# A change to a kernel

A Trainium2 kernel in raw Bass. Each change is traced through the code before it is run; then its result is given, and at the end why.

## The inputs

From the reference program:

~~~python
kernel_name = 'mk_conv_attn_hybrid_d2_conv_nchw512_r4_e4db18'
~~~

The reference program's inputs, by name, type and shape:

~~~text
x: float32 [16, 128, 32, 32]
L0_conv_gamma: float32 [1]
L0_conv_beta: float32 [1]
L1_attn_Wq: float32 [128, 128]
L1_attn_Wk: float32 [128, 128]
L1_attn_Wv: float32 [128, 128]
L1_attn_Wo: float32 [128, 128]
L1_attn_bo: float32 [128]
L1_ffn_gate_w: float32 [4, 128]
L1_ffn_thr_w: float32 [1, 128]
L1_ffn_fc1_w: float32 [4, 128, 128]
L1_ffn_lora_A: float32 [4, 128, 16]
L1_ffn_lora_B: float32 [4, 16, 128]
L1_ffn_fc2_w: float32 [4, 128, 128]
~~~

## The kernel

This version passes the check below. Parts that the changes do not touch are left out, as marked.

~~~python
import math
from contextlib import ExitStack
import concourse.bass as bass
from concourse import mybir
F32 = mybir.dt.float32
BF16 = mybir.dt.bfloat16
ALU = mybir.AluOpType
ACT = mybir.ActivationFunctionType
AX = mybir.AxisListType
P = 128
B = 16
# ... lines 12 to 17 stand in the diff
EPS_LOG = 1e-8
GROUP = 4
EPS_GN = 1e-5
TINY = 1e-30
TINY_LOG = 1e-18
SQUARINGS = 7
TAYLOR = [1.0 / math.factorial(n) for n in range(7)]
QUADS = B // 4
class Memory:
    pass
class Count:
    def __init__(self, sem, base=0):
        self.sem, self.base, self.n = sem, base, 0
    def up(self, ins, by=1):
        self.n += by
        ins.then_inc(self.sem, by)
        return self.value()
    def value(self):
        return self.base + self.n
def chained(eng, count, ins):
    hold(eng, count.sem, count.up(ins))
def hold(eng, sem, value):
    eng.wait_ge(sem, value)
    eng.sem_inc(Passed.sem, 1)
class Passed:
    sem = None
def refine_root(nc, eng, sem, at, root, of, spare):
    nc.vector.reciprocal(spare, root).then_inc(sem, 1)
    eng.wait_ge(sem, at + 1)
    nc.vector.tensor_tensor(spare, spare, of, ALU.mult).then_inc(sem, 1)
# ... lines 48 to 52 left out
def constants(nc, mem):
    with ExitStack() as ctx:
        filled = ctx.enter_context(nc.semaphore("filled"))
        block = ctx.enter_context(nc.Block())
        @block.gpsimd
        def _(pool):
            nc.gpsimd.memset(mem.ident[:], 0.0).then_inc(filled, 1)
# ... lines 60 to 67 left out
            nc.gpsimd.affine_select(out=mem.ident[:], in_=mem.ident[:], compare_op=ALU.not_equal, fill=1.0,
# ... lines 69 to 80 left out
def column_norms(nc, mem, sems, base):
    squares_ready, squares_used, norms_summed = sems
    def act_part(act, source_ready, ready_at, norms_ready):
        for c in range(4):
# ... lines 85 to 87 left out
            nc.scalar.activation(mem.product[c % 2][:, :].rearrange("p (m n) -> p m n", m=4),
                                 mem.even[:, 4 * c:4 * c + 4, :], ACT.Square).then_inc(squares_ready, 1)
# ... lines 90 to 92 left out
    def collect(act, c, norms_ready):
        act.wait_ge(norms_summed, base * 4 + c + 1)
        nc.scalar.activation(mem.weights[:, c // 2, 0, 4 * (c % 2):4 * (c % 2) + 4, :],
                             mem.dots[c % 2][:, 0:4 * S].rearrange("p (m j) -> p m j", m=4),
                             ACT.Copy).then_inc(norms_ready, 1)
    def pe_part(pe, norms_ready, ready_base):
        for c in range(4):
# ... lines 100 to 102 left out
            sq = mem.product[c % 2][:, :].rearrange("p (mj r) -> p mj r", r=S)
            for r in range(S):
                last = nc.tensor.matmul(mem.dots[c % 2][:, 0:4 * S], mem.ident[:], sq[:, :, r],
# ... lines 106 to 108 left out
def normalise(nc, mem, x_dram):
    with ExitStack() as ctx:
        def sem(name):
            return ctx.enter_context(nc.semaphore(name))
        loaded, step, act_done, pe_done = sem("x_loaded"), sem("prep_step"), sem("prep_act"), sem("prep_pe")
# ... lines 114 to 116 left out
        sums = ctx.enter_context(nc.sbuf_tensor("sums", [P, 4, B], F32))
        ps = mem.dots[0]
        block = ctx.enter_context(nc.Block())
        tr = "p m (c r) -> p m r c"
        @block.sync
        def _(sp):
            sp.dma_start(mem.odd[:], x_dram).then_inc(loaded, 16)
# ... lines 124 to 132 left out
        def _(act):
            act.wait_ge(step, 2)
            scratch = mem.work[:].rearrange("p s (m n) -> p (s m) n", n=N)
            for m in range(B):
                if m >= 12:
                    act.wait_ge(squared, m - 11)
                nc.scalar.activation(scratch[:, m % 12, :], mem.even[:, m, :], ACT.Square,
# ... lines 140 to 147 left out
        def _(dve):
            dve.wait_ge(loaded, 16)
            nc.vector.tensor_reduce(sums[:, 0, :], mem.odd[:], AX.X, ALU.add).then_inc(step, 1)
            dve.wait_ge(pe_done, 1)
            nc.vector.tensor_tensor(mem.even[:], mem.odd[:],
# ... lines 153 to 155 left out
            nc.vector.tensor_tensor(mem.odd[:].rearrange("p m (r c) -> p m r c", r=S),
                                    mem.even[:].rearrange("p m (r c) -> p m r c", r=S),
                                    mem.even[:].rearrange(tr, c=S), ALU.add).then_inc(step, 1)
# ... lines 159 to 166 left out
            nc.vector.tensor_tensor(mem.even[:], mem.odd[:],
# ... lines 168 to 170 left out
            for h in range(2):
                last = nc.vector.tensor_reduce(sums[:, 2, HB * h:HB * h + HB], mem.weights[:, h, 0], AX.X, ALU.add)
# ... lines 173 to 176 left out
            diag = mem.even[:, :, 0:N:S + 1]
            nc.vector.tensor_tensor(diag, diag, mem.shift[:].rearrange("p (m n) -> p m n", n=1).broadcast_to([P, B, S]),
                                    ALU.add).then_inc(step, 1)
def jacobi(nc, mem):
    with ExitStack() as ctx:
        def sem(name):
            return ctx.enter_context(nc.semaphore(name))
        def small(name, *shape):
            return ctx.enter_context(nc.sbuf_tensor(name, [P, 2] + list(shape), F32))
        twice_dot = small("twice_dot", HB, PAIRS)
        weighed = small("weighed", HB, 2, PAIRS)
        cross = small("cross", HB, PAIRS)
        gap = small("gap", HB, PAIRS)
        radicand = small("radicand", HB, PAIRS)
        root = small("root", HB, PAIRS)
        gap_abs = small("gap_abs", HB, PAIRS)
        gap_sign = small("gap_sign", 2, HB, PAIRS)
        inverse = small("inverse", HB, PAIRS)
        ratio = small("ratio", 2, HB, PAIRS)
        coef = small("coef", HB, 2, PAIRS)
        secant = small("secant", HB, PAIRS)
        cosine = small("cosine", HB, PAIRS)
        moved = small("moved", 2, HB, S)
        scale = small("scale", HB, S)
        prod_ready = [sem(f"prod_ready{h}") for h in range(2)]
        dots_done = [sem(f"dots_done{h}") for h in range(2)]
        dot_read = [sem(f"dot_read{h}") for h in range(2)]
        cross_ready = [sem(f"cross_ready{h}") for h in range(2)]
        gap_ready = [sem(f"gap_ready{h}") for h in range(2)]
        root_ready = [sem(f"root_ready{h}") for h in range(2)]
        sum_ready = [sem(f"sum_ready{h}") for h in range(2)]
        inverse_ready = [sem(f"inverse_ready{h}") for h in range(2)]
        act_step = sem("act_step")
        coef_ready = [sem(f"coef_ready{h}") for h in range(2)]
        sec_ready = [sem(f"sec_ready{h}") for h in range(2)]
# ... lines 212 to 217 stand in the diff
        scale_ready = sem("scale_ready")
        scaled = sem("scaled")
        norms_ready = sem("norms_ready")
        norm_sems = (sem("squares_ready"), None, sem("norms_summed"))
        dve_step, pool_step = sem("dve_step"), sem("pool_step")
        DVE_STEPS, POOL_STEPS, ACT_STEPS = 8, 22, 6
        def columns(buf, h):
            return buf[:, HB * h:HB * h + HB, :].rearrange("p m (j r) -> p m j r", r=S)
        def paired(buf, h):
            return buf[:, HB * h:HB * h + HB, :].rearrange("p m (s j r) -> p m s j r", s=2, r=S)
        def swapped(t):
            return t[:, :, ::-1]
        def over_sides(t):
            return t.rearrange("p m (s j) -> p m s j", s=1).broadcast_to([P, HB, 2, PAIRS])
        def twice(t):
            return t.rearrange("p m (s j) -> p s m j", s=1).broadcast_to([P, 2, HB, PAIRS])
        def places(src, dst):
            inner = dst[:, :, 2:S - 2]
# ... lines 236 to 256 stand in the diff
                        ins = nc.vector.tensor_tensor(to, a, b, ALU.add)
                        if n < 2:
                            step.up(ins)
# ... lines 260 to 266 stand in the diff
                    products(h, mem.even)
                with dve.Fori(0, ROUNDS // 2) as i:
                    round_(k0 + i * 2, mem.even, mem.odd)
                    round_(k0 + i * 2 + 1, mem.odd, mem.even)
# ... lines 271 to 276 stand in the diff
                                             lambda: nc.vector.tensor_tensor(w[:, h, 1], w[:, h, 1], moved[:, h, 0], ALU.mult))):
                        ins().then_inc(left_over, 1)
                        dve.wait_ge(left_over, sw * 6 + h * 3 + n + 1)
                    sb = scale[:, h].rearrange("p m (j r) -> p m j r", r=1).broadcast_to([P, HB, S, S])
                    nc.vector.tensor_tensor(columns(mem.even, h), columns(mem.odd, h), sb, ALU.mult).then_inc(scaled, 1)
                dve.wait_ge(scaled, sw * 2 + 2)
# ... lines 283 to 303 stand in the diff
                    nc.scalar.activation(gap_abs[:, h], gap[:, h], ACT.Abs)
                    nc.scalar.activation(gap_sign[:, h, 1], gap[:, h], ACT.Sign, bias=mem.tiny[:])
                    nc.scalar.activation(gap_sign[:, h, 0], gap[:, h], ACT.Sign, scale=-1.0, bias=mem.minus_tiny[:])
                    act.wait_ge(dots_done[h], k + 1)
                    nc.scalar.activation(twice_dot[:, h].rearrange("p m j -> p (m j)"), mem.dots[h][:, 0:P], ACT.Copy,
                                         scale=2.0).then_inc(dot_read[h], 1)
                    act.wait_ge(cross_ready[h], k + 1)
                    chained(act, step, nc.scalar.activation(root[:, h], radicand[:, h], ACT.Ln, bias=mem.tiny_log[:]))
                    nc.scalar.activation(root[:, h], root[:, h], ACT.Exp, scale=0.5).then_inc(root_ready[h], 1)
                    act.wait_ge(sum_ready[h], k + 1)
                    chained(act, step, nc.scalar.activation(inverse[:, h], root[:, h], ACT.Ln))
                    nc.scalar.activation(inverse[:, h], inverse[:, h], ACT.Exp, scale=-1.0).then_inc(inverse_ready[h], 1)
# ... lines 316 to 333 stand in the diff
                    act.wait_ge(scale_log, sw * 2 + h + 1)
                    nc.scalar.activation(scale[:, h], scale[:, h], ACT.Exp, scale=0.5).then_inc(scale_ready, 1)
                column_norms(nc, mem, norm_sems, sw)[0](act, scaled, (sw * 2 + 1, sw * 2 + 2), norms_ready)
        @block.gpsimd
        def _(pool):
            def round_(k):
                step = Count(pool_step, k * POOL_STEPS)
                for h in range(2):
                    w = mem.weights[:, h, 1].rearrange("p m (s j) -> p m s j", s=2)
                    norm = mem.weights[:, h, 0].rearrange("p m (s j) -> p m s j", s=2)
                    chained(pool, step, nc.gpsimd.tensor_tensor(gap[:, h], norm[:, :, 1], norm[:, :, 0], ALU.subtract))
                    nc.gpsimd.tensor_tensor(radicand[:, h], gap[:, h], gap[:, h], ALU.mult).then_inc(gap_ready[h], 1)
                    hold(pool, dot_read[h], k + 1)
                    chained(pool, step, nc.gpsimd.tensor_tensor(weighed[:, h], swapped(w), over_sides(twice_dot[:, h]),
                                                                ALU.mult))
                    chained(pool, step, nc.gpsimd.tensor_tensor(cross[:, h], weighed[:, h, :, 0], weighed[:, h, :, 1],
                                                                ALU.mult))
                    nc.gpsimd.tensor_tensor(radicand[:, h], radicand[:, h], cross[:, h], ALU.add).then_inc(cross_ready[h], 1)
                    hold(pool, root_ready[h], k + 1)
                    nc.gpsimd.tensor_tensor(root[:, h], root[:, h], gap_abs[:, h], ALU.add).then_inc(sum_ready[h], 1)
                    hold(pool, inverse_ready[h], k + 1)
                    chained(pool, step, nc.gpsimd.tensor_tensor(ratio[:, h], twice(inverse[:, h]), gap_sign[:, h], ALU.mult))
                    by_pair = ratio[:, h].rearrange("p s m j -> p m s j")
                    nc.gpsimd.tensor_tensor(coef[:, h], weighed[:, h], by_pair, ALU.mult).then_inc(coef_ready[h], 1)
                    hold(pool, coef_ready[h], k + 1)
                    chained(pool, step, nc.gpsimd.tensor_tensor(secant[:, h], coef[:, h, :, 0], coef[:, h, :, 1], ALU.mult))
                    nc.gpsimd.tensor_tensor(secant[:, h], mem.one[:], secant[:, h], ALU.subtract).then_inc(sec_ready[h], 1)
                    mv = moved[:, h].rearrange("p k m (s j) -> p k m s j", s=2)
                    chained(pool, step, nc.gpsimd.tensor_tensor(cross[:, h], cross[:, h], mem.half[:], ALU.mult))
                    chained(pool, step, nc.gpsimd.tensor_tensor(mv[:, 0], over_sides(cross[:, h]), by_pair, ALU.mult))
                    step.up(nc.gpsimd.tensor_tensor(mv[:, 0], mv[:, 0], norm, ALU.add))
                    hold(pool, cos_ready[h], k + 1)
                    chained(pool, step, nc.gpsimd.tensor_tensor(secant[:, h], secant[:, h], cosine[:, h], ALU.mult))
                    chained(pool, step, nc.gpsimd.tensor_tensor(secant[:, h], mem.two[:], secant[:, h], ALU.subtract))
                    chained(pool, step, nc.gpsimd.tensor_tensor(cosine[:, h], cosine[:, h], secant[:, h], ALU.mult))
                    nc.gpsimd.tensor_tensor(mv[:, 1], w, over_sides(cosine[:, h]), ALU.mult).then_inc(moved_ready[h], 1)
                    hold(pool, weights_ready[h], k + 1)
            for h in range(2):
                nc.gpsimd.memset(mem.weights[:, h, 1], 1.0).then_inc(ones_ready, 1)
            pool.wait_ge(ones_ready, 2)
            with pool.Fori(0, SWEEPS) as sw:
                with pool.Fori(0, ROUNDS) as i:
                    round_(sw * ROUNDS + i)
                hold(pool, left_over, sw * 6 + 6)
                hold(pool, norms_ready, sw * 4 + 4)
def logarithm(nc, mem):
    with ExitStack() as ctx:
        def sem(name):
            return ctx.enter_context(nc.semaphore(name))
        def per_column(name):
            return ctx.enter_context(nc.sbuf_tensor(name, [P, 2, HB, S], F32))
        true_square, true_length, hat_length = (per_column(n) for n in ("true_square", "true_length", "hat_length"))
        height, root_height, spare = (per_column(n) for n in ("height", "root_height", "log_spare"))
        factor = ctx.enter_context(nc.sbuf_tensor("factor", [P, B, S], F32))
        banks = mem.banks
        spectrum, step = sem("spectrum"), sem("log_step")
# ... lines 390 to 392 left out
        stage = mem.product[0].rearrange("p (r q j) -> p r q j", q=4, j=S)
        tcol = mem.work[:, 1].rearrange("p (k r) -> p k r", r=S)
        logs = mem.odd[:].rearrange("p (a b) n -> p a (b n)", a=QUADS)
        hat_square, left_over = mem.weights[:, :, 0], mem.weights[:, :, 1]
        fac2 = factor[:].rearrange("p (h m) c -> p h m c", h=2)
        block = ctx.enter_context(nc.Block())
        @block.scalar
        def _(act):
# ... lines 401 to 407 left out
            with act.Fori(0, QUADS) as g:
                for b in range(8):
                    act.wait_ge(turned, g * 8 + b + 1)
                    nc.scalar.activation(tcol[:, :, 4 * b:4 * b + 4],
                                         banks[b % 4][:].rearrange("p (r k) -> p k r", r=4), ACT.Copy).then_inc(turned_out, 1)
                for b in range(0, 8, 2):
                    act.wait_ge(formed, g * 8 + b + 1)
                    nc.scalar.activation(logs[:, g, 512 * b:512 * b + 512], banks[4 + b % 4][:], ACT.Copy)\
                        .then_inc(formed_out[0], 1)
        @block.vector
        def _(dve):
# ... lines 419 to 422 left out
            sh = mem.shift[:].rearrange("p (h m n) -> p h m n", h=2, n=1).broadcast_to([P, 2, HB, S])
# ... lines 424 to 433 left out
            with dve.Fori(0, QUADS) as g:
                fb = factor[:, bass.ds(g * 4, 4), :].rearrange("p q (j r) -> p q j r", r=1).broadcast_to([P, 4, S, S])
                src = mem.even[:, bass.ds(g * 4, 4), :].rearrange("p q (j r) -> p q j r", r=S)
                nc.vector.tensor_tensor(stage.rearrange("p r q j -> p q j r"), src, fb, ALU.mult).then_inc(staged, 1)
# ... lines 438 to 442 left out
            nc.vector.tensor_reduce(factor[:, 0, :], mem.odd[:].rearrange("p a (b n) -> p n (a b)", n=S), AX.X,
                                    ALU.add).then_inc(summed, 1)
        @block.tensor
        def _(pe):
            with pe.Fori(0, QUADS) as g:
                hold(pe, staged, g + 1)
                for b in range(8):
                    if b >= 4:
                        hold(pe, turned_out, g * 8 + b - 3)
                    for r in range(4):
                        last = nc.tensor.matmul(banks[b % 4][:, P * r:P * r + P],
                                                stage[:, 4 * b + r].rearrange("p q j -> p (q j)"), mem.ident[:],
# ... lines 455 to 469 left out
def quad_products(nc, bank, left, right, first):
    for k in range(16):
        for q in range(4):
            rows = slice(S * q, S * q + S)
            last = nc.tensor.matmul(bank[rows, S * k:S * k + S], left[rows, first + k, :], right[rows, first + k, :],
                                    start=True, stop=True)
    return last
def exponential(nc, mem, gamma_dram, beta_dram):
    TM = 32
# ... lines 479 to 481 left out
    with ExitStack() as ctx:
        def sem(name):
            return ctx.enter_context(nc.semaphore(name))
        def tile(name):
            return ctx.enter_context(nc.sbuf_tensor(name, [P, TM, S], F32))
        a1, a2, a3, low, high = (tile(n) for n in ("a1", "a2", "a3", "low", "high"))
        power = [tile("power0"), tile("power1")]
        scal = ctx.enter_context(nc.sbuf_tensor("scal", [P, 4], F32))
        offset = ctx.enter_context(nc.sbuf_tensor("offset", [P, S], F32))
        eye = ctx.enter_context(nc.sbuf_tensor("eye", [P, 2, S], F32))
        loaded, step, eyes = sem("gb_loaded"), sem("exp_step"), sem("eyes")
# ... lines 493 to 495 left out
        banks = mem.banks
        logs = mem.odd[:].rearrange("p m n -> p (m n)")
        block = ctx.enter_context(nc.Block())
# ... lines 499 to 506 left out
        def _(pool):
            for n, v in enumerate((c[0], c[3])):
# ... lines 509 to 511 left out
            for k, v in enumerate((c[0], c[3])):
# ... lines 513 to 518 left out
        def _(dve):
# ... lines 520 to 529 left out
            with dve.Fori(0, TILES) as t:
# ... lines 531 to 535 left out
                chained(dve, k, nc.vector.scalar_tensor_tensor(high[:], a1[:], c[4], over(eye[:, 1]), ALU.mult, ALU.add))
                dve.wait_ge(copied, t * (2 * STEPS) + 2)
                nc.vector.scalar_tensor_tensor(low[:], a2[:], c[2], low[:], ALU.mult, ALU.add)
                chained(dve, k, nc.vector.scalar_tensor_tensor(high[:], a2[:], c[5], high[:], ALU.mult, ALU.add))
# ... lines 540 to 547 left out
        def _(act):
            with act.Fori(0, TILES) as t:
                for n in range(STEPS):
# ... lines 551 to 553 left out
                    for g in range(2):
                        act.wait_ge(product_done, t * (2 * STEPS) + 2 * n + g + 1)
                        src = banks[2 * (n % 4) + g][:]
# ... lines 557 to 560 left out
                        nc.scalar.activation(out, src, ACT.Copy).then_inc(copied, 1 if n != 1 or g == 0 else 1)
# ... lines 562 to 566 left out
        def _(pe):
            with pe.Fori(0, TILES) as t:
                for n in range(STEPS):
                    left, right = {0: (a1, a1), 1: (a1, a2), 2: (a3, high)}.get(n, (power[(n - 1) % 2],) * 2)
                    for g in range(2):
                        if n == 0:
                            hold(pe, a_ready, t + 1)
                        elif n == 2:
# ... lines 575 to 578 left out
def back_to_channels(nc, mem, x_dram):
    with ExitStack() as ctx:
        def sem(name):
            return ctx.enter_context(nc.semaphore(name))
        loaded, staged, turned, added = sem("x_again"), sem("back_staged"), sem("back_turned"), sem("back_added")
        stage = [mem.work[:, n].rearrange("p (c k) -> p c k", k=P) for n in range(2)]
        powers = mem.odd[:].rearrange("p (g b) n -> p g (b n)", g=QUADS)
        banks = mem.banks
        block = ctx.enter_context(nc.Block())
        @block.sync
        def _(sp):
            sp.dma_start(mem.even[:], x_dram).then_inc(loaded, 16)
# ... lines 591 to 594 left out
        def _(act):
            with act.Fori(0, QUADS) as g:
                nc.scalar.activation(stage[0].rearrange("p c k -> p k c"),
                                     powers[:, g, :].rearrange("p (k c) -> p k c", c=S), ACT.Copy).then_inc(staged, 1)
                act.wait_ge(turned, g * 8 + 8)
        @block.tensor
        def _(pe):
            with pe.Fori(0, QUADS) as g:
                hold(pe, staged, g + 1)
                for b in range(8):
                    if b >= 4:
                        hold(pe, added, g * 8 + b - 3)
                    for n in range(4):
                        last = nc.tensor.matmul(banks[b % 4][:, P * n:P * n + P], stage[0][:, 4 * b + n, :], mem.ident[:],
# ... lines 609 to 612 left out
        def _(dve):
            dve.wait_ge(loaded, 16)
            with dve.Fori(0, QUADS) as g:
                for b in range(8):
                    dve.wait_ge(turned, g * 8 + b + 1)
                    d = mem.even[:, bass.ds(g * 4, 4), :].rearrange("p q (r c) -> p q r c", c=S)[:, :, :, 4 * b:4 * b + 4]
# ... lines 619 to 621 left out
HEADS = 8
DH = P // HEADS
SLOT = 32
GROUPS = 2
QB = N // 2
# ... lines 627 to 640 left out
class Tiles:
    def __init__(self, sb):
# ... lines 643 to 656 left out
        self.ident = sb("w_ident", [P, P], BF16)
# ... lines 658 to 690 left out
def load_weights(nc, mem, w, dram):
    with ExitStack() as ctx:
        def sem(name):
            return ctx.enter_context(nc.semaphore(name))
        cleared, loaded, turned, copied, selected = (sem(n) for n in ("w_cleared", "w_loaded", "w_turned", "w_copied",
                                                                      "w_selected"))
        gates = ctx.enter_context(nc.sbuf_tensor("gates", [EXPERTS + 1, P], F32))
# ... lines 698 to 700 left out
        banks = mem.banks
        DMAS = 3 + 8 + 1 + 1 + 1 + 1 + 1 + 4 + 1
        block = ctx.enter_context(nc.Block())
        pads = (w.wo[:], w.lora_a[:], lora_bt, w.select[:], w.stack_q[:], w.stack_k[:])
        @block.gpsimd
        def _(pool):
# ... lines 707 to 720 left out
            for stack, parts in ((w.stack_q, PARTS_Q), (w.stack_k, PARTS_K)):
                for term, part in enumerate(parts):
                    to = stack[:, :, part, DH * term:DH * term + DH]
                    nc.gpsimd.affine_select(out=to, in_=to, compare_op=ALU.not_equal, fill=1.0, base=0,
# ... lines 725 to 727 left out
            nc.gpsimd.tensor_copy(w.ident[:], mem.ident[:]).then_inc(selected, 1)
# ... lines 729 to 750 left out
        def _(pe):
            pe.wait_ge(loaded, 16 * DMAS)
            for e in range(EXPERTS):
                nc.tensor.matmul(banks[0][:, P * e:P * e + P], fc1[:, e, :], mem.ident[:], start=True, stop=True)
                nc.tensor.matmul(banks[1][:, P * e:P * e + P], fc2[:, e, :], mem.ident[:], start=True, stop=True)
                nc.tensor.matmul(banks[2][:, RANK * e:RANK * e + RANK], lora_b[:, e, :], mem.ident[0:RANK, 0:RANK],
                                 start=True, stop=True)
            nc.tensor.matmul(banks[3][:, 0:EXPERTS + 1], gates[:], mem.ident[0:EXPERTS + 1, 0:EXPERTS + 1],
# ... lines 759 to 834 left out
def image_pass(nc, mem, w, s, out_dram, general):
    banks = mem.banks
    first = B if general else 0
    def tokens(b):
        return mem.even[:, bass.ds(b - first, 1), :].rearrange("p m n -> p (m n)")
    def norm_pe(pe, n, source):
# ... lines 841 to 849 left out
        for t in range(KT):
            last = nc.tensor.matmul(banks[t // 4][:, P * (t % 4):P * (t % 4) + P],
                                    w.root_wide[:, t, :], mem.ident[:], start=True, stop=True)
# ... lines 853 to 881 left out
    def project_pe(pe, b):
# ... lines 883 to 892 left out
        for c in range(CHUNKS):
            which, h, k = c // 16, c // 2 % HEADS, c % 2
# ... lines 895 to 902 left out
            stack = (w.stack_q, w.stack_k)[which]
            for part in range(3):
                last = nc.tensor.matmul(banks[STACK_BANKS[c % 4]][0:DEPTH, :], stack[:, h, part, :],
                                        w.parts[:, which, part, QB * k:QB * k + QB], start=(part == 0), stop=(part == 2))
# ... lines 907 to 911 left out
    def part_of(c, part):
        return w.parts[:, c // 2, part, QB * (c % 2):QB * (c % 2) + QB]
    def stack_to(c):
        which, h, k = c // 16, c // 2 % HEADS, c % 2
        return (w.q, w.k)[which][0:DEPTH, h, QB * k:QB * k + QB]
    def factor_of(c):
        return float(DH) ** -0.5 if c < 2 else 1.0
    def project_act(act, b):
        for c in range(4):
            act.wait_ge(s.projected, b * 3 + c // 2 + 1)
            nc.scalar.activation(part_of(c, 0), banks[c][:], ACT.Copy, scale=factor_of(c)).then_inc(s.first_parts, 1)
        for c in range(4):
            act.wait_ge(s.first_rests, b * 4 + c + 1)
            nc.scalar.activation(part_of(c, 1), rests(c), ACT.Copy).then_inc(s.second_parts, 1)
        act.wait_ge(s.projected, b * 3 + 3)
        for n in range(2):
            last = nc.scalar.activation(w.v[:, 4 * n:4 * n + 4, :, 0:DH],
                                        banks[4 + n][:].rearrange("p (t h d) -> p t h d", t=4, d=DH), ACT.Copy)
        last.then_inc(s.v_out, 1)
        for c in range(0, CHUNKS, 2):
            act.wait_ge(s.stacked, b * CHUNKS + c + 1)
            nc.scalar.activation(stack_to(c), banks[STACK_BANKS[c % 4]][0:DEPTH, :], ACT.Copy).then_inc(s.stack_out_act, 1)
# ... lines 934 to 944 left out
    def slot(j):
        return slice(SLOT * j, SLOT * j + SLOT)
# ... lines 947 to 956 left out
    def fast_pe(pe, b):
        base = b * UNITS
        for u in range(UNITS + 1):
            for i in range(16):
                if u < UNITS:
# ... lines 962 to 964 left out
                    elif i == 0 and u >= 1:
# ... lines 966 to 986 left out
            if u < UNITS:
                hold(pe, s.max_spread, base + u + 1)
                for i in range(16):
                    t, j = i // 4, i % 4
                    last = nc.tensor.matmul(banks[j][DEPTH:DEPTH + SHIFT_ROWS, P * t:P * t + P], w.shift[:, i, :],
                                            w.ident[:], start=True, stop=True)
# ... lines 993 to 1005 left out
    def finish_act(act, n, done, done_at):
        act.wait_ge(done, done_at)
        nc.scalar.activation(w.o[:], banks[7][:], ACT.Copy).then_inc(s.gathered, 1)
# ... lines 1009 to 1030 left out
    def shift_act(act, b, u):
        g, qb = where(u)
        act.wait_ge(s.max_turned, b * UNITS + u + 1)
        for j in range(4):
            last = nc.scalar.activation(w.q[DEPTH:DEPTH + SHIFT_ROWS, 4 * g + j, QB * qb:QB * qb + QB],
                                        banks[j][DEPTH:DEPTH + SHIFT_ROWS, :], ACT.Copy)
        last.then_inc(s.shifted, 1)
    def fast_dve(dve, b):
        for u in range(UNITS):
# ... lines 1040 to 1047 left out
            chained(dve, k, nc.vector.tensor_reduce(w.top[:], w.best[:, :, :, 0], AX.X, ALU.max))
            rest, part = w.minus, w.shift
            chained(dve, k, nc.vector.tensor_scalar(rest[:, 0], w.top[:], -1.0, None, ALU.mult))
            chained(dve, k, nc.vector.tensor_copy(part[:, :, 0], rest[:, 0]))
            chained(dve, k, nc.vector.tensor_tensor(rest[:, 1], rest[:, 0], part[:, :, 0], ALU.subtract))
            chained(dve, k, nc.vector.tensor_copy(part[:, :, 1], rest[:, 1]))
            nc.vector.tensor_tensor(part[:, :, 2], rest[:, 1], part[:, :, 1], ALU.subtract).then_inc(s.max_spread, 1)
            chained(dve, k, nc.vector.tensor_reduce(w.eighth[:], w.best[:, :, :, 7], AX.X, ALU.max))
            k.up(nc.vector.tensor_tensor(w.eighth[:], w.eighth[:], w.top[:], ALU.subtract))
            chained(dve, k, nc.vector.tensor_scalar(w.top[:], w.top[:], -MARGIN, None, ALU.add))
            k.up(nc.vector.scalar_tensor_tensor(w.widest[:, 0], w.eighth[:], MARGIN, w.widest[:, 0], ALU.add, ALU.max))
            near = w.best[:].rearrange("p i o e -> p i (o e)")
            chained(dve, k, nc.vector.tensor_tensor(near, near, w.top[:].rearrange("p (i n) -> p i n", n=1)
                                                    .broadcast_to([P, 16, 8 * OCTANTS]), ALU.is_gt))
            chained(dve, k, nc.vector.tensor_reduce(w.eighth[:], near, AX.X, ALU.add))
            chained(dve, k, nc.vector.scalar_tensor_tensor(w.widest[:, 1], w.eighth[:], -float(TOPK), w.widest[:, 1],
# ... lines 1064 to 1067 left out
    def general_pe(pe, b):
        for u in range(UNITS):
            g, _ = where(u)
            for i in range(16):
                n = 16 * u + i
                if n >= 2:
                    hold(pe, s.g_copied, (b - first) * 64 + n - 1)
                score_pe(pe, b, u, i, None)
                hold(pe, s.g_masked, (b - first) * 64 + n + 1)
                if n >= 1:
                    hold(pe, s.g_turned_out, (b - first) * 64 + n)
                for kt in range(KT):
                    last = nc.tensor.matmul(banks[4 + kt // 4][:, P * (kt % 4):P * (kt % 4) + P],
                                            w.masked[:, P * kt:P * kt + P], mem.ident[:], start=True, stop=True)
                last.then_inc(s.g_turned, 1)
                hold(pe, s.g_turned_out, (b - first) * 64 + n + 1)
# ... lines 1084 to 1091 left out
    def general_act(act, b):
        for u in range(UNITS):
            for i in range(16):
                n = 16 * u + i
                act.wait_ge(s.scored, b * 64 + n + 1)
                for k in range(2):
                    last = nc.scalar.activation(w.scores[:, QB * k:QB * k + QB], banks[2 * (i % 2) + k][:], ACT.Copy)
                last.then_inc(s.g_copied, 1)
                act.wait_ge(s.g_ranked, (b - first) * 64 + n + 1)
                nc.scalar.activation(w.masked, w.scores, ACT.Exp, bias=w.minus_top[:]).then_inc(s.g_exp, 1)
                act.wait_ge(s.g_turned, (b - first) * 64 + n + 1)
                if n >= 1:
                    act.wait_ge(s.g_pv, (b - first) * 64 + n)
                for k in range(2):
                    last = nc.scalar.activation(w.turned[:, 4 * k:4 * k + 4, :].rearrange("p k n -> p (k n)"),
                                                banks[4 + k][:], ACT.Copy)
# ... lines 1108 to 1110 left out
            finish_act(act, b * UNITS + u, s.g_pv, (b - first) * 64 + 16 * u + 16)
    def general_dve(dve, b):
        for u in range(UNITS):
            for i in range(16):
                n = 16 * u + i
                hold(dve, s.g_copied, (b - first) * 64 + n + 1)
                k = Count(s.rank_steps, ((b - first) * 64 + n) * 8)
                source = w.scores
                for r in range(TOPK // 8):
                    chained(dve, k, nc.vector.max(w.eight[:, r, :], source))
                    chained(dve, k, nc.vector.match_replace(w.rest, w.eight[:, r, :], source, NEGATIVE))
                    source = w.rest
                nc.vector.tensor_scalar(w.minus_top[:], w.eight[:, 0, 0:1], -1.0, None, ALU.mult).then_inc(s.g_ranked, 1)
                dve.wait_ge(s.g_exp, (b - first) * 64 + n + 1)
# ... lines 1125 to 1134 left out
    def join_dve(dve, b):
        dve.wait_ge(s.joined, b + 1)
        with_b(dve, b)
        for k in range(2):
            part = slice(QB * k, QB * k + QB)
            last = nc.vector.scalar_tensor_tensor(w.t[:, part], banks[4 + k][:], w.bo[:], tokens(b)[:, part],
# ... lines 1141 to 1144 left out
    def experts_pe(pe, b):
# ... lines 1146 to 1167 left out
        for t in range(KT):
            last = nc.tensor.matmul(banks[6 + t // 4][0:LORA, P * (t % 4):P * (t % 4) + P], w.gate_wide[:, t, :],
                                    mem.ident[:], start=True, stop=True)
# ... lines 1171 to 1175 left out
    def experts_act(act, b):
# ... lines 1177 to 1183 left out
        for k in range(2):
            act.wait_ge(s.low, b * 2 + k + 1)
            last = nc.scalar.activation(w.low[:, k, :], banks[4 + k][0:LORA, :], ACT.Copy)
        last.then_inc(s.low_out, 1)
    GATE_STEPS = 13
    def experts_dve(dve, b):
# ... lines 1190 to 1197 left out
        chained(dve, k, nc.vector.tensor_reduce(w.gate_sum[:], logits, AX.X, ALU.max))
        chained(dve, k, nc.vector.tensor_tensor(gate, logits, over(w.gate_sum[:]), ALU.subtract))
# ... lines 1200 to 1204 left out
        chained(dve, k, nc.vector.tensor_reduce(w.gate_sum[:], gate, AX.X, ALU.add))
        k.up(nc.vector.reciprocal(w.threshold[:], w.threshold[:]))
        chained(dve, k, nc.vector.reciprocal(w.gate_sum[:], w.gate_sum[:]))
        chained(dve, k, nc.vector.tensor_tensor(gate, gate, over(w.gate_sum[:]), ALU.mult))
        chained(dve, k, nc.vector.tensor_tensor(gate, gate, over(w.threshold[:]), ALU.subtract))
        chained(dve, k, nc.vector.tensor_scalar(gate, gate, 0.0, None, ALU.max))
        chained(dve, k, nc.vector.tensor_reduce(w.gate_sum[:], gate, AX.X, ALU.add))
        chained(dve, k, nc.vector.scalar_tensor_tensor(w.gate_sum[:], w.gate_sum[:], 0.0, w.gate_sum[:], ALU.is_equal,
                                                       ALU.add))
        chained(dve, k, nc.vector.reciprocal(w.gate_sum[:], w.gate_sum[:]))
# ... lines 1215 to 1225 left out
        for n in range(2):
            part = slice(QB * n, QB * n + QB)
            last = nc.vector.tensor_tensor(w.t[:, part], w.t[:, part], banks[n][:], ALU.add)
# ... lines 1229 to 1251 left out
    def sp_image(sp, b):
        sp.wait_ge(s.finished, b + 1)
        sp.dma_start(out_dram[:, bass.ds(b - first, 1), :], w.t[:].rearrange("p (m n) -> p m n", m=1)).then_inc(s.stored, 16)
    return pe_image, act_image, dve_image, sp_image
def attention_and_experts(nc, mem, w, out_dram):
    with ExitStack() as ctx:
        s = PassSemaphores(lambda name: ctx.enter_context(nc.semaphore(name)))
        usual, general = (image_pass(nc, mem, w, s, out_dram, which) for which in (False, True))
        widest_ready, widest_turned, flag_ready = (ctx.enter_context(nc.semaphore(n)) for n in
                                                   ("widest_ready", "widest_turned", "flag_ready"))
        block = ctx.enter_context(nc.Block())
        def once(eng, n):
            with eng.Fori(0, B) as b:
                usual[n](eng, b)
        def again(eng, n):
            eng.wait_ge(flag_ready, 1)
            flag = eng.value_load(mem.flag[0:1, 0:1], min_val=0, max_val=1)
            with eng.If(flag > 0):
                with eng.Fori(B, 2 * B) as b:
# ... lines 1271 to 1274 left out
        def _(pe):
            once(pe, 0)
            pe.wait_ge(widest_ready, 1)
            nc.tensor.matmul(mem.banks[0][0:1, 0:P], w.top[:, 0:1], mem.ident[:], start=True, stop=True)\
# ... lines 1279 to 1296 left out
        def _(sp):
            sp.sem_inc(s.stored, 16)
            once(sp, 3)
            sp.wait_ge(s.stored, 16 * (B + 1))
            again(sp, 3)
def hybrid_kernel(nc, dram, out):
    x_dram = dram["x"].rearrange("b c h w -> c b (h w)")
    out_dram = out.rearrange("b c h w -> c b (h w)")
    with ExitStack() as ctx:
        mem = Memory()
        def sb(name, shape, dtype=F32):
            return ctx.enter_context(nc.sbuf_tensor(name, shape, dtype))
        mem.flag = ctx.enter_context(nc.sbuf_tensor("flag", [1, 1], mybir.dt.int32))
        mem.ident = sb("ident", [P, P])
        mem.group = sb("group", [P, P])
        mem.quad_mean = sb("quad_mean", [P, P])
        mem.tiny = sb("tiny", [P, 1])
        mem.eps_gn = sb("eps_gn", [P, 1])
        mem.minus_tiny, mem.tiny_log = sb("minus_tiny", [P, 1]), sb("tiny_log", [P, 1])
# ... lines 1316 to 1322 stand in the diff
        with ExitStack() as first:
            mem.odd = first.enter_context(nc.sbuf_tensor("odd", [P, B, N], F32))
            with ExitStack() as spectral:
                mem.weights = spectral.enter_context(nc.sbuf_tensor("weights", [P, 2, 2, HB, S], F32))
                mem.work = spectral.enter_context(nc.sbuf_tensor("work", [P, 3, HB * PAIRS * S], F32))
                mem.product = [mem.work[:, 0], mem.work[:, 2]]
                normalise(nc, mem, x_dram)
                jacobi(nc, mem)
                logarithm(nc, mem)
            exponential(nc, mem, dram["gamma"], dram["beta"])
            mem.work = first.enter_context(nc.sbuf_tensor("work2", [P, 2, HB * PAIRS * S], F32))
            back_to_channels(nc, mem, x_dram)
        w = Tiles(sb)
        load_weights(nc, mem, w, dram)
        attention_and_experts(nc, mem, w, out_dram)
INPUTS = dict(x="x", gamma="L0_conv_gamma", beta="L0_conv_beta", wq="L1_attn_Wq", wk="L1_attn_Wk", wv="L1_attn_Wv",
              wo="L1_attn_Wo", bo="L1_attn_bo", gate="L1_ffn_gate_w", thr="L1_ffn_thr_w", fc1="L1_ffn_fc1_w",
              lora_a="L1_ffn_lora_A", lora_b="L1_ffn_lora_B", fc2="L1_ffn_fc2_w")
def kernel(**inputs):
    import numpy as np
# ... lines 1343 to 1353 left out
~~~

## The check

Each version is built for the chip and then run in the instruction-level simulator with its race detector on. The run must end, and the outputs must be finite and agree with the reference within bounds. A version can fail by a data race, a semaphore race, a deadlock, NaN or inf, wrong values, a read of memory that it has not written, or a refusal by the build. The simulator fills memory that was never written with NaN and refuses most reads of bytes that still belong to an earlier tile.

## Change 1, to the kernel above

~~~diff
--- before.py
+++ after.py
@@ -12,6 +12,7 @@
 S = 32
 N = S * S
 HB = B // 2
+BY_PE = 2
 PAIRS = S // 2
 ROUNDS = S - 1
 SWEEPS = 6
@@ -212,6 +213,9 @@
         cos_ready = [sem(f"cos_ready{h}") for h in range(2)]
         moved_ready = [sem(f"moved_ready{h}") for h in range(2)]
         weights_ready = [sem(f"weights_ready{h}") for h in range(2)]
+        part_ready = [sem(f"part_ready{h}") for h in range(2)]
+        rotated_ready = [sem(f"rotated_ready{h}") for h in range(2)]
+        rotated_out = [sem(f"rotated_out{h}") for h in range(2)]
         ones_ready = sem("ones_ready")
         left_over = sem("left_over")
         scale_log = sem("scale_log")
@@ -236,21 +240,38 @@
             return [(inner, src[:, :, :, 1:PAIRS - 1]), (dst[:, :, 0:2], src[:, :, :, 0]),
                     (dst[:, :, S - 1:S - 3:-1], src[:, :, :, PAIRS - 1])]
         block = ctx.enter_context(nc.Block())
+        mine, others = slice(0, HB - BY_PE), slice(HB - BY_PE, HB)
+        rotated = mem.psum[:, 2:2 + 2 * BY_PE, :].rearrange("p (m s) (j r) -> p m s j r", s=2, r=S)
+        def partners(h):
+            part = (mem.work[:, 0:2] if h == 0 else mem.work[:, 2:0:-1])
+            return part.rearrange("p s (m j r) -> p m s j r", m=HB, r=S)
         @block.vector
         def _(dve):
-            def products(h, buf):
+            def products(h, buf, put_at=None):
                 g = paired(buf, h)
-                nc.vector.tensor_tensor(mem.product[h][:, :].rearrange("p (m j r) -> p m j r", m=HB, r=S),
-                                        g[:, :, 0], g[:, :, 1], ALU.mult).then_inc(prod_ready[h], 1)
+                product = mem.product[h][:, :].rearrange("p (m j r) -> p m j r", m=HB, r=S)
+                for which in (mine, others):
+                    if which is others and put_at is not None:
+                        dve.wait_ge(rotated_out[h], put_at)
+                    nc.vector.tensor_tensor(product[:, which], g[:, which, 0], g[:, which, 1], ALU.mult)\
+                        .then_inc(prod_ready[h], 1)
             def round_(k, src, dst, last=False):
                 step = Count(dve_step, k * DVE_STEPS)
                 for h in range(2):
-                    part = (mem.work[:, 0:2] if h == 0 else mem.work[:, 2:0:-1])
-                    part = part.rearrange("p s (m j r) -> p m s j r", m=HB, r=S)
+                    part = partners(h)
                     dve.wait_ge(coef_ready[h], k + 1)
                     cb = coef[:, h].rearrange("p m s (j r) -> p m s j r", r=1).broadcast_to([P, HB, 2, PAIRS, S])
-                    chained(dve, step, nc.vector.tensor_tensor(part, swapped(paired(src, h)), cb, ALU.mult))
-                    g, d = paired(src, h), columns(dst, h)
+                    partner = swapped(paired(src, h))
+                    for which in ((mine, others) if last else (others, mine)):
+                        if which is others and last and h == 1:
+                            dve.wait_ge(rotated_out[0], k + 1)
+                        ins = nc.vector.tensor_tensor(part[:, which], partner[:, which], cb[:, which], ALU.mult)
+                        if which is others:
+                            ins.then_inc(part_ready[h], 1)
+                        else:
+                            chained(dve, step, ins)
+                    part = part[:, mine]
+                    g, d = paired(src, h)[:, mine], columns(dst, h)[:, mine]
                     for n, ((to, a), (_, b)) in enumerate(zip(places(g, d), places(part, d))):
                         if n == 0:
                             to = to.rearrange("p m (s j) r -> p m s j r", s=2)
@@ -260,7 +281,7 @@
                         else:
                             chained(dve, step, ins)
                     if not last:
-                        products(h, dst)
+                        products(h, dst, k + 1)
             with dve.Fori(0, SWEEPS) as sw:
                 k0 = sw * ROUNDS
                 for h in range(2):
@@ -271,6 +292,7 @@
                 round_(k0 + ROUNDS - 1, mem.even, mem.odd, last=True)
                 w = mem.weights
                 for h in range(2):
+                    dve.wait_ge(rotated_out[h], (sw + 1) * ROUNDS)
                     dve.wait_ge(scale_ready, sw * 2 + h + 1)
                     for n, ins in enumerate((lambda: nc.vector.tensor_tensor(moved[:, h, 0], scale[:, h], scale[:, h], ALU.mult),
                                              lambda: nc.vector.reciprocal(moved[:, h, 0], moved[:, h, 0]),
@@ -283,21 +305,46 @@
                 dve.wait_ge(norms_ready, sw * 4 + 4)
         @block.tensor
         def _(pe):
-            def round_(k):
-                for h in range(2):
-                    hold(pe, prod_ready[h], k + 1)
-                    pr = mem.product[h][:, :].rearrange("p (mj r) -> p mj r", r=S)
-                    for r in range(S):
-                        last = nc.tensor.matmul(mem.dots[h][:, 0:P], mem.ident[:], pr[:, :, r],
-                                                start=(r == 0), stop=(r == S - 1))
-                    last.then_inc(dots_done[h], 1)
+            def dots(k, h):
+                hold(pe, prod_ready[h], (k + 1) * 2)
+                pr = mem.product[h][:, :].rearrange("p (mj r) -> p mj r", r=S)
+                for r in range(S):
+                    last = nc.tensor.matmul(mem.dots[h][:, 0:P], mem.ident[:], pr[:, :, r],
+                                            start=(r == 0), stop=(r == S - 1))
+                last.then_inc(dots_done[h], 1)
+            def rotate(k, h, src):
+                hold(pe, part_ready[h], k + 1)
+                for m in range(HB - BY_PE, HB):
+                    for side in range(2):
+                        to = mem.banks[2 + 2 * (m - HB + BY_PE) + side]
+                        for n, of in enumerate((paired(src, h), partners(h))):
+                            last = nc.tensor.matmul(to, mem.ident[:], of[:, m, side].rearrange("p j r -> p (j r)"),
+                                                    start=(n == 0), stop=(n == 1))
+                last.then_inc(rotated_ready[h], 1)
+            def round_(k, src, before):
+                dots(k, 0)
+                if before is not None:
+                    rotate(k - 1, 1, before)
+                dots(k, 1)
+                rotate(k, 0, src)
             with pe.Fori(0, SWEEPS) as sw:
-                with pe.Fori(0, ROUNDS) as i:
-                    round_(sw * ROUNDS + i)
+                k0 = sw * ROUNDS
+                round_(k0, mem.even, None)
+                with pe.Fori(0, ROUNDS // 2) as i:
+                    round_(k0 + i * 2 + 1, mem.odd, mem.even)
+                    round_(k0 + i * 2 + 2, mem.even, mem.odd)
+                rotate(k0 + ROUNDS - 1, 1, mem.even)
                 column_norms(nc, mem, norm_sems, sw)[1](pe, norms_ready, sw * 4)
         @block.scalar
         def _(act):
-            def round_(k):
+            def put_rotated(k, h, dst):
+                act.wait_ge(rotated_ready[h], k + 1)
+                for n, (to, a) in enumerate(places(rotated, columns(dst, h)[:, others])):
+                    if n == 0:
+                        to = to.rearrange("p m (s j) r -> p m s j r", s=2)
+                    last = nc.scalar.activation(to, a, ACT.Copy)
+                last.then_inc(rotated_out[h], 1)
+            def round_(k, src, dst, first=False):
                 step = Count(act_step, k * ACT_STEPS)
                 for h in range(2):
                     act.wait_ge(gap_ready[h], k + 1)
@@ -316,18 +363,26 @@
                     act.wait_ge(sec_ready[h], k + 1)
                     chained(act, step, nc.scalar.activation(cosine[:, h], secant[:, h], ACT.Ln))
                     nc.scalar.activation(cosine[:, h], cosine[:, h], ACT.Exp, scale=-1.0).then_inc(cos_ready[h], 1)
+                    if h == 1:
+                        put_rotated(k, 0, dst)
+                    elif not first:
+                        put_rotated(k - 1, 1, src)
                     act.wait_ge(moved_ready[h], k + 1)
-                    src = moved[:, h].rearrange("p k m (s j) -> p (k m) s j", s=2)
-                    dst = mem.weights[:, h].rearrange("p k m c -> p (k m) c")
-                    for n, (to, a) in enumerate(places(src, dst)):
+                    now = moved[:, h].rearrange("p k m (s j) -> p (k m) s j", s=2)
+                    then = mem.weights[:, h].rearrange("p k m c -> p (k m) c")
+                    for n, (to, a) in enumerate(places(now, then)):
                         if n == 0:
                             to = to.rearrange("p m (s j) -> p m s j", s=2)
                         last = nc.scalar.activation(to, a, ACT.Copy)
                     last.then_inc(weights_ready[h], 1)
             nc.scalar.preload_act_table_set("natural_log_exp_and_others")
             with act.Fori(0, SWEEPS) as sw:
-                with act.Fori(0, ROUNDS) as i:
-                    round_(sw * ROUNDS + i)
+                k0 = sw * ROUNDS
+                round_(k0, mem.even, mem.odd, first=True)
+                with act.Fori(0, ROUNDS // 2) as i:
+                    round_(k0 + i * 2 + 1, mem.odd, mem.even)
+                    round_(k0 + i * 2 + 2, mem.even, mem.odd)
+                put_rotated(k0 + ROUNDS - 1, 1, mem.odd)
                 for h in range(2):
                     act.wait_ge(weights_ready[h], (sw + 1) * ROUNDS)
                     nc.scalar.activation(scale[:, h], mem.weights[:, h, 1], ACT.Ln).then_inc(scale_log, 1)
@@ -1316,7 +1371,8 @@
         mem.one, mem.two, mem.half = (sb(n, [P, HB, PAIRS]) for n in ("one", "two", "half"))
         mem.shift = sb("shift", [P, B])
         mem.even = sb("even", [P, B, N])
-        mem.banks = [ctx.enter_context(nc.psum_tensor(f"bank{i}", [P, 512], F32)) for i in range(8)]
+        mem.psum = ctx.enter_context(nc.psum_tensor("psum", [P, 8, 512], F32))
+        mem.banks = [mem.psum[:, i, :] for i in range(8)]
         mem.dots = mem.banks[0:2]
         Passed.sem = ctx.enter_context(nc.semaphore("passed"))
         constants(nc, mem)
~~~

### Trace

1. Hunks.
- `BY_PE = 2`: two of the eight images of each half go to the PE.
- New semaphores `part_ready`, `rotated_ready`, `rotated_out`, two each.
- Vector: `products` and the partner multiply are split into `mine` (m 0..5) and `others` (m 6, 7). The adds cover `mine` only. There are new waits on `rotated_out`.
- `products(h, dst, k + 1)`; before scaling, a wait for `rotated_out[h]` at (sw+1)*31.
- Tensor: `dots` waits for (k+1)*2; `rotate` writes banks 2..5; rounds are interleaved.
- Scalar: `put_rotated` copies banks 2..5 into the destination's `others`.
- PSUM: one tensor `[P, 8, 512]`; `mem.banks` become slices of it.

2. Semaphore arithmetic. `products` now increments `prod_ready[h]` twice per call. One sweep has one initial call plus 30 non-last rounds, so 31*2 = 62. `hold(pe, prod_ready[h], (k + 1) * 2)` gives 2 for k=0, 62 for k=30, and 64 for k=31, the first of sweep 1. `part_ready`, `rotated_ready` and `rotated_out` each rise once per round per half, matching waits of k+1 and (sw+1)*31. Each has a single incrementing engine. On the Vector engine one half has one chained multiply (`mine`) plus three adds, 4 steps, so 8 per round, equal to `DVE_STEPS`; the `others` multiply uses `part_ready` instead.

3. Buffer parity. Vector: k0+2i goes even to odd, k0+2i+1 odd to even, and the last, k0+30, even to odd. PE: `round_(k0, mem.even, None)`, then i=0 gives k0+1 with src odd and before even, then k0+2 with src even and before odd; i=14 ends at k0+30 with src even. The trailing `rotate(k0 + ROUNDS - 1, 1, mem.even)` fits. Scalar: round k0 has dst odd; round k0+1 (odd, even) does `put_rotated(k - 1, 1, src)` into odd, the destination of k0. The trailing put goes to odd. All three agree.

4. Arithmetic of the rotation. The old sum was g[s] + swapped(src)[s]*coef[s]. `rotate` accumulates `paired(src, h)` with start and `partners(h)` with stop in bank 2 + 2*(m-6) + side: m=6 uses banks 2 and 3, m=7 banks 4 and 5. `rotated` views banks 2..5 as (m s), so the indices coincide. Each group is 512 fp32 in one bank with its own start, so no group clears another's bits. For h=1 `partners` is slots 2 and 1, the same view the Vector engine writes. `mem.ident` is fp32 and already serves `dots`.

5. Does `work` slot 1, shared by both halves, get overwritten while the PE reads it? Round k, h=0 writes slots 0 and 1, images 6 and 7, then raises `part_ready[0]`. Before h=1 writes slot 1 `others`, `products(0, dst, k+1)` has executed `dve.wait_ge(rotated_out[h], put_at)`. That is raised after Scalar waited for `rotated_ready[0]` >= k+1, so after the PE read. In the last round no products follow, and `if which is others and last and h == 1: dve.wait_ge(rotated_out[0], k + 1)` takes that role. From h=1 back to h=0 of round k+1, `products(1, ...)` waits for `rotated_out[1]`. From sweep to sweep, the wait for (sw+1)*31 serves. Closed. Within a round the `mine` regions are never read by `rotate`, only by the Vector engine and `dots`.

6. Does a product overwrite a partner in use, or the reverse? `products` `others` for slot 0 or 2 follows the same `rotated_out` wait. `products` `mine` follows the third add, whose `chained` wait carries the cumulative count of all three adds. The partner multiply replaces the product that `dots(k, h)` read; `coef_ready[h]` at k+1 comes after `dot_read`, hence after `dots_done`. Closed.

7. PSUM banks 2..5 serve both halves. `rotate(k, 0)` must follow the Scalar read of `put_rotated(k-1, 1)`: it waits for `part_ready[0]` at k+1, issued after the Vector engine passed `rotated_out[1]` >= k. `rotate(k, 1)` needs `part_ready[1]`, issued after `rotated_out[0]` >= k+1, in the last round by the special wait. Dots stay in banks 0 and 1, so PE and Scalar never share a bank unordered, which matters because the Trainium skill's PSUM page says a bank collision raises an error rather than stalling.

8. Is there a cycle of waits? Take round k.
- PE: dots(k,0), rotate(k-1,1), dots(k,1), rotate(k,0).
- dots(k,0) needs `products(0)` of round k-1, which waits for the put (k-1,0) that Scalar does in its round k-1, h=1, after `cos_ready[1]`. That chain needs dots(k-1,1) and no later Vector work.
- rotate(k-1,1) needs the Vector h=1 multiply of round k-1, reached directly after `products(0)`.
- Scalar round k, h=0 runs through `cos_ready[0]` with dots(k,0) and GpSimd only, then does the put (k-1,1).
- That releases `products(1)`, so dots(k,1), then Vector round k h=0, `part_ready[0]`, rotate(k,0), and Scalar's h=1 put.

Every edge goes forward. First round: `first=True` skips the put and `before is None` skips the rotate. Last round: the multiply of h=1 waits for `rotated_out[0]` at k+1, given in Scalar's round before the trailing put, and rotate(k0+30,1) follows. No cycle.

9. Source columns of `others`. After a sweep's first round, rotate reads src images 6 and 7 written by Scalar one round earlier; the chain is `rotated_out`, then the Vector engine, then `part_ready`, then PE. Scalar overwrites that buffer in round k+1 after `rotated_ready[h]` >= k+2, behind rotate(k) on PE, and behind the Vector multiply and product, which precede that round's `part_ready`. At the sweep's end, scaling writes even after `rotated_out[h]`, so after the last PE read of even, and reads an odd that is fully written. Closed. `column_norms` overwrites products on Scalar, which itself waited for the last `rotated_ready`; the `scaled` wait covers the Vector reads.

10. Completion of the three copies in `put_rotated`: only the last increments. The Trainium skill calls the Scalar queue strict FIFO, so the last completes after the other two; the weights copy next to it has the same shape of signalling.

11. Operands. Scalar reads PSUM over several banks in one instruction; the Trainium skill's errata page says trn2 allows that. The first copy is m, s, then j and r contiguous, which fits the 4-D pattern; 2*2*14*32 = 1792 elements. The reversed destination for columns 31, 30 has shape [P, 2, 2, 32], matching its source. Vector slices `[:, which]` only shorten the m dimension of patterns already in use. `mem.psum` takes 16 KiB per partition, the same eight banks. `banks[i][:]`, `.rearrange` and `bank[rows, ...]` work on slices, as `mem.product`, also a slice, is used that way. Code in left-out lines that uses `banks` is not visible.

12. Weighing. No fault was found. The riskiest new access is the PE's read of shared slot 1 of `work`, closed by `dve.wait_ge(rotated_out[h], put_at)` and, in the last round, by `dve.wait_ge(rotated_out[0], k + 1)`. Residual doubt is in the builder's acceptance of the new Scalar patterns. The forecast is a pass.

Verdict before the run: it passes the check (chance of passing: 84 in 100).

### Result

The version passed the check.

## Why change 1 passed

A near version failed with a data race:

~~~text
PsumBankConflict: PSUM bank conflict (core 0): PE WRITE(psum) and the earlier Activation READ(psum) both use PSUM bank 2, partitions 0-31, and nothing orders them: the earlier instruction is Activation instruction #1020 and engine PE is only synchronized with Activation instructions through #1015.
Prior Instruction I-1392 : ACT Activation out=[dt.float32@odd_set+7136:[[16384, 128], [1024, 2], [-32, 2], [1, 32]]] in=[dt.float32@psum_set+1504:[[4096, 128], [512, 4], [1, 32]], 0, 1, 0] func=ActivationFunctionType.Copy  update:S[rotated_out0]++1
[cut]
~~~

From that version to this one:

~~~diff
--- before.py
+++ after.py
@@ -265,5 +265,5 @@
                     for which in ((mine, others) if last else (others, mine)):
                         if which is others and last and h == 1:
-                            dve.wait_ge(rotated_ready[0], k + 1)
+                            dve.wait_ge(rotated_out[0], k + 1)
                         ins = nc.vector.tensor_tensor(part[:, which], partner[:, which], cb[:, which], ALU.mult)
                         if which is others:
~~~

The easiest break was in the last round of a sweep. Banks 2..5 and slot 1 of `work` serve both halves in turn. In ordinary rounds `products(0, dst, k + 1)` runs `dve.wait_ge(rotated_out[h], put_at)` before the Vector engine's h=1 multiply raises `part_ready[1]`. The last round skips `products`, so only `if which is others and last and h == 1:` with `dve.wait_ge(rotated_out[0], k + 1)` stands there. PE's `rotate` waits for `part_ready[h]` alone, so the order between Scalar's reads of the banks and PE's next writes reaches it through the Vector engine.

The near version waited for `rotated_ready[0]`, which PE itself raises when half 0's matmuls are done. That keeps slot 1 safe but says nothing of Scalar's copies. Its message shows this: PE writes bank 2 while an Activation read is unordered. That read updates `rotated_out0` and has a `-32` step, so it is the third copy of `put_rotated` for h=0, into `odd`; the PE write is likely the first matmul of `rotate(k0 + ROUNDS - 1, 1, mem.even)`. The rule comes from the message, and the skill's PSUM page agrees: two engines on one bank and quadrant at once collide.

On a chip. No chip run of this version is shown, and a pass in the simulator leaves that open.

The trace in hindsight. The forecast was right. Step 7 decided it: "`rotate(k, 1)` needs `part_ready[1]`, issued after `rotated_out[0]` >= k+1, in the last round by the special wait".

Step 11 is right in "the first copy is m, s, then j and r contiguous": `inner` pairs with `src[:, :, :, 1:PAIRS - 1]`, j 1..14, so j and r merge to 448 elements, and `"p m (s j) r -> p m s j r"` puts s outside j, so columns 2..15 of `dst` take s = 0 and columns 16..29 take s = 1, each a contiguous run of 448. The count 2*2*14*32 = 1792 is right.

Step 12 ranks slot 1 of `work` as the riskiest access. In the last round `rotated_ready[0]` would have sufficed for that; the banks needed `rotated_out[0]`. The line named is still the right one. The pass settles the doubt over the Scalar patterns and the left-out users of `banks` under this check.

To carry over. When two halves share PSUM banks between PE and Scalar, check at each reuse, the last round included, that the wait is on the reader's semaphore (`rotated_out`) and not on the writer's own (`rotated_ready`).
